# Normalised quantised convolutions followed by a top-two mixture-of-experts feed-forward layer

A Trainium2 kernel in raw Bass, and a series of changes to it. Each change is traced through the code, then its result is given.

The kernel keeps the activations as stripes of 512 columns in SBUF, normalises them, quantises them and convolves them twice, and then routes every token to two experts. GpSimd scatters the token rows by expert into DRAM, and a loop over NT tiles of up to 512 rows runs the experts. In each tile VectorE splits rows into a rounded part and a remainder, TensorE transposes them and forms the hidden products, ScalarE applies SiLU and copies PSUM out, VectorE multiplies the two branches, and TensorE projects back. Result rows are scattered to DRAM, gated and added to the activations. Each engine runs its own program, and counting semaphores such as `mul_rdy`, `w2_rdy`, `split_rdy` and `yr_sb`, several of them given a starting count, order all shared buffers.

## The inputs

The reference program's inputs, by name, type and shape:

~~~text
x: float32 [64, 64, 16, 16]
L0_conv_gamma1: float32 [64]
L0_conv_beta1: float32 [64]
L0_conv_w1: float32 [64, 64, 3, 3]
L0_conv_gamma2: float32 [64]
L0_conv_beta2: float32 [64]
L0_conv_w2: float32 [64, 64, 3, 3]
L0_conv_pat: int32 [3, 3]
L0_ffn_router_w: float32 [8, 64]
L0_ffn_w1: float32 [8, 682, 64]
L0_ffn_w2: float32 [8, 64, 682]
L0_ffn_w3: float32 [8, 682, 64]
~~~

## The kernel

This version passes the check below. Parts that the changes do not touch are left out, as marked.

~~~python
from contextlib import ExitStack
import concourse.bass as bass
from concourse import mybir
ALU = mybir.AluOpType
ACT = mybir.ActivationFunctionType
AX = mybir.AxisListType
F32 = mybir.dt.float32
F32R = mybir.dt.float32r
BF16 = mybir.dt.bfloat16
I32 = mybir.dt.int32
RED_MAX = bass.bass_isa.ReduceOp.max
ROUND = 1.5 * 2.0 ** 23
LEVELS = 15.0
NOT_CHOSEN = -1e30
def conv_moe_kernel(nc, x, gamma1, beta1, w1, gamma2, beta2, w2, pat, router_w, ew1, ew2, ew3, out):
    N, C, H, W = x.shape
    E, HID, _ = ew1.shape
    HW = H * W
    HALF = N // 2
    S = 512
    IMG = S // HW
    NS = HALF * HW // S
    G = S // 128
    GH = 2 * G
    NP = NS // 2
    GP = 2 * GH
    TOK = N * HW
    TAPS = 9
    ROW = C + 2
    T = 512
    TH = T // 2
    REG = TOK + T
    DUMMY = E * REG
    SNAPS = (4, 6, 8, 10, 12, 14, NS)
    FULL = [(2 * TOK * n // NS - E * (T - 1)) // T // 2 * 2 for n in SNAPS]
    AHEAD = SNAPS[0] + 2
    NF = FULL[-1]
    NH = ((2 * TOK - NF * T) // TH + E - 1 + 1) // 2 * 2
    NT = NF + NH // 2
    NPAD = E * (TH // 128)
    HT = HID // 128
    HR = HID - HT * 128
    KT = HT + 1
    WST = (2 * HT + 1) * 128
    LV = len(SNAPS)
# ... lines 46 to 49 left out
    xs = nc.dram_tensor("expert_rows", [E * REG + TH, ROW], F32).ap()
    yout = nc.dram_tensor("result_rows", [2 * TOK, C], F32).ap()
    wsc = nc.dram_tensor("expert_w13", [E * 128, WST], F32).ap()
    w2sc = nc.dram_tensor("expert_w2", [E * 128, KT * C], F32).ap()
    with ExitStack() as ctx:
        def sb(name, shape, dt=F32):
            return ctx.enter_context(nc.sbuf_tensor(name, shape, dt))
        def sem(name):
            return ctx.enter_context(nc.semaphore(name))
        bank = [ctx.enter_context(nc.psum_tensor(f"bank{i}", [128, 512], F32)) for i in range(8)]
# ... lines 60 to 114 left out
        m1 = sb("route_max", [128, GP])
        mm = sb("route_pref", [128, GP])
        oh = sb("one_hot", [128, 2, GP, E])
        chosen = sb("chosen", [128, GP + 1, E], BF16)
# ... lines 119 to 133 left out
        pads = [sb(f"pad_now{u}", [128, 1], I32) for u in range(2)]
        wr = sb("w13_rows", [128, 2, HT, C])
        wt = sb("w13_tail", [128, C])
        wr2 = sb("w2_rows", [C, HID])
        wsp = sb("w13_split", [128, 2 * HT + 1, 2, C], F32R)
        wstk = sb("w13_stacked", [128, WST], F32R)
        w2s = sb("w2_stacked", [128, KT, C])
        wbuf = [[sb(f"w13_{u}", [128, WST], F32R)[:, :] for u in range(2)]]
        w2buf = [[sb(f"w2_{u}", [128, KT, C])[:, :, :] for u in range(2)]]
        wbuf.append([wsp[:, :, :, :].rearrange("p t d c -> p (t d c)"), wstk[:, :]])
        w2buf.append([yb[:, u * KT * C:(u + 1) * KT * C].rearrange("p (k c) -> p k c", k=KT) for u in range(2)])
        free = [0]
        def carve(*shape):
            n = 1
            for d in shape:
                n *= d
            v = cb[:, free[0]:free[0] + n]
            free[0] += n
            assert free[0] <= NS * S
            if len(shape) == 1:
                return v
            names = "abc"[:len(shape)]
            return v.rearrange(f"p ({' '.join(names)}) -> p {' '.join(names)}",
                               **{names[i]: shape[i] for i in range(1, len(shape))})
        xrow = [carve(4, ROW) for u in range(2)]
        hl = [carve(4, 2, C) for u in range(2)]
        sbuf = [carve(T) for u in range(3)]
        hbuf = [carve(T) for u in range(4)]
        second = [carve(4) for u in range(2)]
        ysb = [carve(T) for u in range(2)]
        yrow = [carve(4, C) for u in range(2)]
        dest_all = sb("dest_all", [128, NT, 4], I32)
        destc = [sb(f"dest_now{u}", [128, 4], I32) for u in range(2)]
        xT = [[sb(f"xT_{p}_{u}", [128, T], F32R) for u in range(2)] for p in ("hi_lo", "lo_hi")]
        RING = 4
        yk = [[yb[:, (RING * k + v) * GP * C:(RING * k + v + 1) * GP * C] for v in range(RING)] for k in range(2)]
        x_in = [sem(f"x_in{u}") for u in range(2)]
        small_in = sem("small_in")
        gb_in = sem("gamma_beta_in")
        const_p = sem("const_pool")
# ... lines 174 to 256 left out
        def wait_apart(eng, sem_, value):
            eng.wait_ge(sem_, value)
            eng.sem_inc(passed, 1)
        def stripe(t, s):
            return t[:, bass.ds(s * S, S)]
        def pipelined(eng, front, back, n):
            front(0, 0)
            front(1, 1)
            back(0, 0)
            front(2, 0)
            back(1, 1)
            with eng.Fori(1, n // 2 - 1) as turn:
                i = 2 * turn
                front(i + 1, 1)
                back(i, 0)
                front(i + 2, 0)
                back(i + 1, 1)
            front(n - 1, 1)
            back(n - 2, 0)
            back(n - 1, 1)
        def pairs(eng, step):
            step(0, first=True)
            with eng.Fori(1, NP - 2) as p:
                step(p)
            step(NP - 2, last=2)
            step(NP - 1, last=1)
        def tiles(eng, tile):
            tile(0, 0, (0, 0, 0), first=True)
            tile(1, 1, (0, 0, 0))
            tile(2, 0, (0, 0, 0))
            tile(3, 1, (0, 0, 0))
            with eng.Fori(2, NF // 2 - 1) as pair_:
                j = 2 * pair_
                tile(j, 0, (0, 0, 0))
                tile(j + 1, 1, (0, 0, 0))
            tile(NF - 2, 0, (0, 0, 1))
            tile(NF - 1, 1, (0, 1, 1))
            with eng.Fori(NF // 2, NT // 2 - 1) as pair_:
                j = 2 * pair_
                tile(j, 0, (1, 1, 1))
                tile(j + 1, 1, (1, 1, 1))
            tile(NT - 2, 0, (1, 1, 1), last=2)
            tile(NT - 1, 1, (1, 1, 1), last=1)
# ... lines 300 to 303 left out
        def w_bank(b):
            return bank[6 + b % 2]
# ... lines 306 to 308 left out
        def gate_of(k, p):
            return gate[:, k, bass.ds(2 * p, 2), :].rearrange("p a g -> p (a g)").unsqueeze(2).broadcast_to([128, GP, C])
        NSMALL = 2 + 1 + 1
        block = ctx.enter_context(nc.Block())
        @block.sync
        def _(sp):
# ... lines 315 to 342 left out
            def weights2_in(e):
                sp.dma_start(wr2[:], ew2[bass.ds(e, 1), :, :].rearrange("a c h -> (a c) h")).then_inc(w2_in, 16)
            def weights_out(e):
                sp.dma_start(wsc[bass.ds(e * 128, 128), :], wstk[:].bitcast(F32)).then_inc(w_out, 16)
                sp.dma_start(w2sc[bass.ds(e * 128, 128), :], w2s[:].rearrange("p k c -> p (k c)")).then_inc(w_out, 16)
# ... lines 348 to 360 left out
            def scattered(stripes):
                for u in range(2):
                    sp.wait_ge(scat[u], 16 * 2 * GH * (stripes // 2))
            def load_rows(j, u, two=0):
                sp.wait_ge(split_rdy, j + 1)
                n = T >> two
                for i in range(1 + two):
                    at = tmap[0:1, two, bass.ds(2 * j - 2 * NF + i if two else j, 1)]
                    src = sp.value_load(at, min_val=0, max_val=DUMMY if two else DUMMY - T)
                    sp.dma_start(xrow[u][:, 2 * i:2 * i + n // 128, :],
                                 xs[bass.ds(src, n), :].rearrange("(p g) c -> p g c", g=n // 128)
                                 ).then_inc(xr_in[i][u], 16)
            def load_weights(j, u, two=0, first=False):
                for i in range(1 + two):
                    at = tmap[0:1, 2 + two, bass.ds(2 * j - 2 * NF + i if two else j, 1)]
                    exp = sp.value_load(at, min_val=0, max_val=(E - 1) * 128)
                    if not first and i == 0:
                        sp.wait_ge(h1_rdy, KT * j - KT)
                    sp.dma_start(wbuf[i][u].bitcast(F32), wsc[bass.ds(exp, 128), :]).then_inc(wt_in[i][u], 16)
                    if not first and i == 0:
                        sp.wait_ge(w2_rdy, KT // 2 * j - KT // 2 + 2)
                    sp.dma_start(w2buf[i][u].rearrange("p k c -> p (k c)"), w2sc[bass.ds(exp, 128), :]
                                 ).then_inc(wt_in[i][u], 16)
# ... lines 384 to 412 left out
            def results(p, v):
                sp.wait_ge(fin_rdy, 2 * p + 2)
                for k in range(2):
                    sp.dma_start(yk[k][v].rearrange("q (i n) -> q i n", i=2),
                                 yout[bass.ds(p * 4 * S + k * TOK, 4 * S), :]
                                 .rearrange("(i q g) c -> q i (g c)", i=2, g=GH)).then_inc(yk_in[v], 16)
# ... lines 419 to 423 left out
        def _(pool):
            def made(ins, n=[0]):
                n[0] += 1
                ins.then_inc(p_step, 1)
                pool.wait_ge(p_step, n[0])
# ... lines 429 to 450 left out
            P = nc.gpsimd
# ... lines 452 to 468 left out
            def stage(s, u):
                wait_apart(pool, slot_rdy, s + 1)
                if not isinstance(s, int) or s >= 2:
                    wait_apart(pool, scat[u], (s - u) * 128)
                nc.gpsimd.tensor_copy(rows[u][:], rows_all[:, bass.ds(s, 1)].rearrange("p a g r -> p (a g r)"))
                nc.gpsimd.tensor_copy(slot[u][:], slot_all[:, bass.ds(s, 1)].rearrange("p a k -> p (a k)")
                                      ).then_inc(staged, 1)
                wait_apart(pool, staged, s + 1)
            def scatter(u, k, groups=range(GH)):
                for g in groups:
                    nc.gpsimd.indirect_dma_start(
                        xs, bass.IndirectOffsetOnAxis(ap=slot[u][:, k * GH + g:k * GH + g + 1], axis=0),
                        rows[u][:, g * ROW:g * ROW + ROW], None).then_inc(scat[u], 16)
            def scatter_stripe(s, u):
                stage(s, u)
                scatter(u, 0)
                scatter(u, 1)
# ... lines 486 to 491 left out
            def scatter_y(j, u):
                wait_apart(pool, yr_sb, j + 3)
                for g in range(4):
                    nc.gpsimd.indirect_dma_start(
                        yout, bass.IndirectOffsetOnAxis(ap=destc[u][:, g:g + 1], axis=0),
                        yrow[u][:, g, :], None, bounds_check=2 * TOK - 1, oob_is_err=False
                    ).then_inc(y_out[u], 16)
# ... lines 499 to 506 left out
            def four_tiles(j, s, u):
                stage(s, u)
                for i in range(4):
                    scatter(u, i // 2, range(i % 2 * G, i % 2 * G + G))
                    scatter_y(j + i, i % 2)
# ... lines 512 to 520 left out
            def pads_and_tiles(n, j):
                for v in range(2):
                    scatter_pad(n + 2 * v, 0)
                    scatter_pad(n + 2 * v + 1, 1)
                    scatter_y(j + v, v)
# ... lines 526 to 532 left out
            def gate2(p, v):
                pool.wait_ge(yk_in[v], (p - v) * (32 // RING) + 32)
                y = yk[1][v].rearrange("p (g c) -> p g c", g=GP)
                nc.gpsimd.tensor_tensor(y, y, gate_of(1, p), ALU.mult).then_inc(g2_rdy, 1)
# ... lines 537 to 541 left out
        def _(act):
# ... lines 543 to 547 left out
            def square(p, v):
                for u in range(2):
                    s = 2 * p + u
                    act.wait_ge(cen_rdy, s + 1)
                    if u == 0:
                        act.wait_ge(var_rdy, p + 1)
                    nc.scalar.activation(sq[:, u, :], cen_ps[v][u][:], ACT.Square).then_inc(sq_rdy, 1)
                    nc.scalar.activation(stripe(yb, s), cen_ps[v][u][:], ACT.Copy).then_inc(y_cen, 1)
            def sd(p, v):
                act.wait_ge(sd_rdy, 2 * p + 1)
                nc.scalar.activation(st[:, 1, :], st[:, 0, :], ACT.Sqrt).then_inc(sd_rdy, 1)
            pipelined(act, square, sd, NP)
            def affine(l, s, u):
                act.wait_ge(qp_rdy, s + l * NS + 1)
                nc.scalar.activation(qt[u][:], stripe(cb if l else yb, s), ACT.Relu,
                                     bias=aff[:, l, 1:2], scale=aff[:, l, 0:1]).then_inc(q_rdy, 1)
            def keep_conv1(s, u):
                act.wait_ge(cv_rdy, s + 3)
                nc.scalar.activation(stripe(cb, s), conv_ps[u][:], ACT.Copy).then_inc(c1_rdy, 1)
            act.wait_ge(bva_rdy, 1)
            nc.scalar.activation(bt[:, 0, 1:2], bt[:, 0, 0:1], ACT.Sqrt).then_inc(bsd_rdy, 1)
# ... lines 569 to 573 left out
            def squares(p):
                for u in range(2):
                    s = 2 * p + u
                    act.wait_ge(x1_rdy, s + 3)
                    nc.scalar.activation(stripe(xb, s), x1[u][:], ACT.Copy).then_inc(x1_kept, 1)
                for u in range(2):
                    act.wait_ge(rT_rdy, 2 * p + u + 1)
                    nc.scalar.activation(sq[:, u, :], rT_ps[u][:], ACT.Square).then_inc(rs_rdy, 1)
            def route(p, first=False, last=0):
                act.wait_ge(rsd_rdy, 2 * p + 1)
                nc.scalar.activation(st[:, 1, :], st[:, 0, :], ACT.Sqrt).then_inc(rsd_rdy, 1)
                if not last:
                    for u in range(2):
                        affine(1, 2 * p + 4 + u, u)
                if not first:
                    wait_apart(act, w_out, 32 * p)
                for b in range(3):
                    n = min(512, WST - 512 * b)
                    act.wait_ge(wt_ps, 4 * p + b + 1)
                    nc.scalar.activation(wstk[:, 512 * b:512 * b + n], w_bank(b)[:, 0:n],
                                         ACT.Copy).then_inc(wt_sb, 1)
                act.wait_ge(wt_ps, 4 * p + 4)
                nc.scalar.activation(w2s[:, 0:HT, :].rearrange("p k c -> p (k c)"), w_bank(3)[:, 0:HT * C],
                                     ACT.Copy)
                nc.scalar.activation(w2s[0:HR, HT, :], w_bank(3)[0:HR, HT * C:KT * C],
                                     ACT.Copy).then_inc(wt_sb, 1)
                if last != 1:
                    squares(p + 1)
            for s in range(4):
                affine(1, s, s % 2)
            squares(0)
            pairs(act, route)
            act.wait_ge(ex_go, 1)
            nc.scalar.activation(lg[:], lg[:], ACT.Exp).then_inc(ex_rdy, 1)
            nc.scalar.activation(top2[:], top2[:], ACT.Exp).then_inc(ex_rdy, 1)
            nc.scalar.activation(silu_first[:], half_col[:, 0:1], ACT.Silu)
            def silu(j, k):
                m = 128 if k < HT else HR
                act.wait_ge(h1_rdy, KT * j + k + 1)
                nc.scalar.activation(sbuf[k % 3][0:m, :], h1_ps[k % 3][0:m, :], ACT.Silu).then_inc(silu_rdy, 1)
            def copy_xT(j, u, part):
                if part == 0:
                    act.wait_ge(xt_rdy, j + 1)
                    nc.scalar.activation(xT[0][u][:], turn_ps[:], ACT.Copy)
                    nc.scalar.activation(xT[1][u][0:C, :], turn_ps[C:2 * C, :], ACT.Copy)
                else:
                    nc.scalar.activation(xT[1][u][C:2 * C, :], turn_ps[0:C, :], ACT.Copy).then_inc(xt_sb, 1)
            def copy_y(j, u):
                act.wait_ge(w2_rdy, KT // 2 * j + KT // 2 + 2)
                act.wait_ge(ro_rdy, j + 1)
                nc.scalar.activation(ysb[u], y_ps[:], ACT.Copy).then_inc(y_sb, 1)
            def tile(j, u, two, first=False, last=0):
                if not first:
                    copy_y(j - 1, 1 - u)
                if last != 1:
                    copy_xT(j + 1, 1 - u, 0)
                silu(j, 2)
                if last != 1:
                    copy_xT(j + 1, 1 - u, 1)
                for k in range(3, KT):
                    silu(j, k)
                if last != 1:
                    silu(j + 1, 0)
                    silu(j + 1, 1)
            copy_xT(0, 0, 0)
            copy_xT(0, 0, 1)
            silu(0, 0)
            silu(0, 1)
            tiles(act, tile)
            copy_y(NT - 1, 1)
            def store(p):
                act.wait_ge(o_rdy, 2 * p + 6)
                for h in range(2):
                    act.dma_start(outv[h, bass.ds(p, 1)].rearrange("a c i p -> (a c) i p"),
                                  xb[64 * h:64 * h + 64, bass.ds(2 * S * p, 2 * S)]
                                  .rearrange("c (i p) -> c i p", i=2 * IMG)).then_inc(o_out, 16)
            with act.Fori(0, NP) as p:
                store(p)
        @block.vector
        def _(dve):
            class Chain:
                base = 0
                def begin(self, n=0, per=0):
                    self.at, self.k, self.per = n, 0, per
                    return self
                def __call__(self, ins, *between):
                    self.k += 1
                    ins.then_inc(self.sem, 1)
                    for work in between:
                        work()
                    dve.wait_ge(self.sem, self.base + self.at * self.per + self.k)
                def end(self):
                    assert self.k == self.per, self.k
            def chain(name):
                c = Chain()
                c.sem = sem(name)
                return c
            V = nc.vector
            one = chain("vector_straight").begin()
            dve.sem_inc(o_rdy, 4)
            for s_ in (qp_rdy, x1_rdy, split_rdy, yr_sb):
                dve.sem_inc(s_, 2)
            dve.sem_inc(mul_rdy, 3)
            for s_ in (rn_rdy, ch_rdy, y_rdy):
                dve.sem_inc(s_, 1)
# ... lines 679 to 689 left out
            dve.wait_ge(const_p, 1)
            one(V.tensor_tensor(centre[:], ident[:], same_half[:], ALU.subtract))
            one(V.tensor_tensor(fold[:], ident[:, 0:C], ident[:, C:2 * C], ALU.add))
            for h in range(2):
# ... lines 694 to 712 left out
            def spread(p, v):
                c = ln.begin(p, 5)
                dve.wait_ge(var_rdy, p + 2)
                V.tensor_scalar(st[:, 0, :], var_ps[v][:, 0:GP], 1e-6, None, ALU.add).then_inc(sd_rdy, 1)
                dve.wait_ge(sd_rdy, 2 * p + 2)
                rstd(c)
                dve.wait_ge(bc_rdy, 2 * p + 2)
                V.tensor_copy(wide[:], st[:, 2, :].unsqueeze(2).broadcast_to([128, GP, C])).then_inc(rstd_rdy, 1)
                c.end()
            def norm(p, v):
                for u in range(2):
                    s = 2 * p + u
                    dve.wait_ge(bc_rdy, s + 3)
                    dve.wait_ge(y_cen, s + 1)
                    V.tensor_tensor(stripe(yb, s), stripe(yb, s), bc_ps[u][:], ALU.mult).then_inc(y_rdy, 1)
                for u in range(2):
                    s = 2 * p + u
                    dve.wait_ge(y_rdy, s + 2)
                    V.bn_stats(bn[:, 0, bass.ds(s, 1), :].rearrange("p a n -> p (a n)"), stripe(yb, s))
            dve.wait_ge(wma_rdy, 1)
            V.reciprocal(wrec[:], wrec[:]).then_inc(wrec_rdy, 1)
            pipelined(dve, spread, norm, NP)
            dve.wait_ge(zero_p, 1)
            for k in range(2):
                dve.wait_ge(wT_rdy, k + 1)
                turned = w_bf[:, 0:TAPS * C].rearrange("p (t c) -> p t c", t=TAPS)
                V.tensor_copy(wblk[0:64, k, :, 0:64], turned[0:64])
                V.tensor_copy(wblk[64:128, k, :, 64:128], turned[64:128]).then_inc(wb_rdy, 1)
            dve.wait_ge(rT2, 1)
            V.tensor_copy(rwt[0:64, 0:E], bank[7][0:64, 0:E])
            V.tensor_copy(rwt[64:128, E:2 * E], bank[7][64:128, 0:E]).then_inc(rwt_rdy, 1)
            def batch_norm(l, of):
                one(V.bn_aggr(mv[:, l, :], bn[:, l].rearrange("p s n -> p (s n)")))
                V.tensor_copy(mv2[:, l, 0:1], mv[:, l, 0:1])
                V.scalar_tensor_tensor(mv2[:, l, 1:2], mv[:, l, 0:1], mv[:, l, 0:1], mv[:, l, 1:2],
# ... lines 748 to 752 left out
                one(V.tensor_tensor(t[:, 0:1], mean, mean, ALU.mult))
                one(V.tensor_tensor(t[:, 0:1], m2_, t[:, 0:1], ALU.subtract))
                V.tensor_scalar(t[:, 0:1], t[:, 0:1], of * of, 1e-5, ALU.mult, ALU.add).then_inc(bva_rdy, 1)
                dve.wait_ge(bsd_rdy, l + 1)
# ... lines 757 to 764 left out
                V.scalar_tensor_tensor(aff[:, l, 1:2], gb[:, 2 * l + 1:2 * l + 2], LEVELS, t[:, 3:4],
                                       ALU.mult, ALU.subtract).then_inc(aff_rdy, 1)
            q_chain = chain("vector_quant")
            def quant_round(l, s, u):
                dve.wait_ge(q_rdy, s + l * NS + 1)
                V.tensor_scalar(qt[u][:], qt[u][:], LEVELS, ROUND, ALU.min, ALU.add).then_inc(q_chain.sem, 1)
            def quant_pad(l, s, u):
                dve.wait_ge(q_chain.sem, s + l * NS + 1)
                dve.wait_ge(cv_rdy, s + l * NS + 1)
                V.tensor_scalar(qpad[u][:, :, 1:H + 1, 1:W + 1],
                                qt[u][:].rearrange("p (i a b) -> p i a b", i=IMG, a=H), -ROUND, None,
                                ALU.add).then_inc(qp_rdy, 1)
            def quantise(l, s, u):
                quant_round(l, s, u)
                quant_pad(l, s, u)
            b_chain = chain("vector_conv1_stats")
            def stats1(s, u):
                dve.wait_ge(c1_rdy, s + 3)
                c = b_chain.begin(s, 1)
                c(V.bn_stats(bn[:, 1, bass.ds(s, 1), :].rearrange("p a n -> p (a n)"), stripe(cb, s)))
                c.end()
# ... lines 786 to 800 left out
            def of_pair(t, p):
                v = t[:, bass.ds(2 * p, 2)]
                return v.rearrange("p a g e -> p (a g) e") if len(t.shape) == 4 else v.rearrange("p a g -> p (a g)")
            def route(p, first=False, last=0):
                c = r_chain.begin(p, 21)
                wideof = lambda a, n: a.unsqueeze(2).broadcast_to([128, a.shape[1], n])
# ... lines 807 to 809 left out
                def high():
                    dve.wait_ge(w_in, 64 * p + 64)
                    V.tensor_copy(wsp[:, 0:2 * HT, 0, :], wr_)
                    V.tensor_copy(wsp[:, 2 * HT, 0, :], wt[:]).then_inc(ws_rdy, 1)
                def low(n):
                    def work():
                        dve.wait_ge(ws_rdy, 2 * p + 1)
                        a = slice(4 * n, min(4 * n + 4, 2 * HT))
                        ins = V.tensor_tensor(wsp[:, a, 1, :], wr_[:, a], wsp[:, a, 0, :].bitcast(F32), ALU.subtract)
                        if 4 * n + 4 >= 2 * HT:
                            V.tensor_tensor(wsp[:, 2 * HT, 1, :], wt[:], wsp[:, 2 * HT, 0, :].bitcast(F32), ALU.subtract
                                            ).then_inc(ws_rdy, 1)
                    return work
                def norm_rows(u):
                    def work():
                        rows_s = rows_all[:, bass.ds(2 * p + u, 1)].rearrange("p a g r -> p (a g) r")
                        ins = V.tensor_tensor(rows_s[:, :, 0:C], rT_ps[u][:].rearrange("p (g c) -> p g c", c=C),
                                              wideof(st[:, 2, GH * u:GH * u + GH], C), ALU.mult)
                        if u == 1:
                            ins.then_inc(rn_rdy, 1)
# ... lines 830 to 876 left out
            pairs(dve, route)
            V.memset(mm[:], 0.0).then_inc(ex_go, 1)
            for level, n in enumerate(SNAPS):
                one(V.tensor_copy(counts[:, level, :], bases[:, n // 2 - 1, :]))
# ... lines 881 to 892 left out
            Z = LV * E
            def less_before(out_, of):
# ... lines 895 to 897 left out
                while step < n:
                    one(V.tensor_tensor(run[:, 1 - at, Z:Z + n], run[:, at, Z:Z + n],
                                        run[:, at, Z - step:Z - step + n], ALU.add))
                    step, at = 2 * step, 1 - at
                one(V.tensor_tensor(out_, of, run[:, at, Z:Z + n], ALU.subtract))
            less_before(flat(tmp), flat(tiles_of))
            def place(a_, in_t, less_, n_of, start, rows_, reg, exps, col):
                one(V.tensor_scalar(a_, less_, tile_no[:, 0:1], None, ALU.add))
                one(V.tensor_tensor(in_t, a_, n_of, ALU.is_lt))
                one(V.scalar_tensor_tensor(in_t, a_, 0.0, in_t, ALU.is_ge, ALU.mult))
                one(V.scalar_tensor_tensor(a_, a_, float(rows_), start, ALU.mult, ALU.add))
                one(V.tensor_tensor(a_, a_, reg, ALU.add))
                one(V.tensor_tensor(a_, a_, in_t, ALU.mult))
# ... lines 911 to 914 left out
                one(V.tensor_reduce(tcol[:, 2 + col:3 + col], in_t, AX.X, ALU.add))
            one(V.tensor_scalar(begin, begin, float(T), None, ALU.mult))
            place(flat(a), flat(in_), flat(tmp), flat(tiles_of), flat(begin), T, flat(region[:]),
                  flat(expert_no[:]), 0)
            V.tensor_copy(twide[:, 0, :], tcol[:, 2:3].broadcast_to([128, 128])).then_inc(map_rdy, 1)
            dve.wait_ge(mapT_rdy, 1)
            V.tensor_scalar(expert_of[:, 0, :], bank[5][:, 128:256], -1.0, float(E), ALU.mult, ALU.add)
            V.tensor_copy(tmap[:, 0, :], bank[5][0:1, 0:128])
            V.tensor_scalar(tmap[:, 2, :], bank[5][0:1, 128:256], 128.0, None, ALU.mult).then_inc(tmap_rdy, 1)
            rest, first, nh, ah, inh, less = (th[:, k] for k in range(6))
            one(V.tensor_scalar(first, tmp[:, LV - 1, :], float(NF), 0.0, ALU.add, ALU.max))
            one(V.tensor_tensor(first, first, tiles_of[:, LV - 1, :], ALU.min))
            one(V.scalar_tensor_tensor(first, first, float(T), begin[:, LV - 1, :], ALU.mult, ALU.add))
            one(V.tensor_tensor(rest, cnt[:, LV - 1, :], first, ALU.subtract))
            one(V.tensor_scalar(nh, rest, TH / 2 - 0.5, 1.0 / TH, ALU.add, ALU.mult))
            one(V.tensor_scalar(nh, nh, ROUND, -ROUND, ALU.add, ALU.add))
            less_before(less, nh)
            place(ah, inh, less, nh, first, TH, region[:, 0, :], expert_no[:, 0, :], 1)
            one(V.tensor_scalar(tcol[:, 4:5], tcol[:, 4:5], -float(DUMMY), float(DUMMY), ALU.mult, ALU.add))
            V.tensor_tensor(tcol[:, 1:2], tcol[:, 1:2], tcol[:, 4:5], ALU.add)
            V.tensor_copy(twide[:, 1, :], tcol[:, 3:4].broadcast_to([128, 128])).then_inc(map_rdy, 1)
            dve.wait_ge(mapT_rdy, 2)
            V.tensor_scalar(expert_of[:, 1, :], bank[5][:, 384:512], -1.0, float(E), ALU.mult, ALU.add)
            V.tensor_copy(tmap[:, 1, :], bank[5][0:1, 256:384])
            V.tensor_scalar(tmap[:, 3, :], bank[5][0:1, 384:512], 128.0, None, ALU.mult).then_inc(tmap_rdy, 1)
            d_chain = chain("vector_split")
            def split(j, u, two=0):
                c = d_chain.begin(j, 2)
                dve.wait_ge(xr_in[0][u], (j - u) * 8 + 16)
                if two:
                    dve.wait_ge(xr_in[1][u], (j - NF - u) * 8 + 16)
                if not isinstance(j, int) or j >= 2:
                    dve.wait_ge(xt_rdy, j - 1)
                xr = xrow[u][:, :, 0:C]
                n = 4 >> two
                for i in range(1 + two):
                    at = bass.ds(2 * j - 2 * NF + i if two else j, 1)
                    ins = V.tensor_scalar(second[u][:, n * i:n * i + n], xrow[u][:, n * i:n * i + n, C + 1],
                                          expert_of[:, two, at], float(TOK), ALU.not_equal, ALU.mult)
                c(ins)
                V.tensor_tensor(dest_all[:, bass.ds(j, 1), :].rearrange("p a g -> p (a g)"), second[u][:],
                                xrow[u][:, :, C], ALU.add)
                c(V.tensor_copy(hl[u][:, :, 0, :].bitcast(F32R), xr))
                V.tensor_tensor(hl[u][:, :, 1, :], xr, hl[u][:, :, 0, :], ALU.subtract).then_inc(split_rdy, 1)
                c.end()
            def hidden(j, u, k):
                n = KT * j + k
                m = 128 if k < HT else HR
                dve.wait_ge(silu_rdy, n + 1)
                if k < HT:
                    dve.wait_ge(h3_rdy, HT * j + k + 1)
                    h3 = h3_ps[k % 3][:]
                else:
                    h3 = h1_ps[k % 3][TAIL3:TAIL3 + HR, :]
                dve.wait_ge(w2_rdy, KT // 2 * j + k // 2 + 1)
                V.tensor_tensor(hbuf[(2 * u + k) % 4][0:m, :], sbuf[k % 3][0:m, :], h3, ALU.mult).then_inc(mul_rdy, 1)
            def rows_out(j, u):
                dve.wait_ge(ro_rdy, j + 3)
                if not isinstance(j, int) or j >= 2:
                    dve.wait_ge(y_out[u], (j - u) * 32)
                V.tensor_copy(destc[u][:], dest_all[:, bass.ds(j, 1), :].rearrange("p a g -> p (a g)"))
                V.tensor_reduce(yrow[u], turn_ps[:].rearrange("p (g h c) -> p g c h", g=4, h=2), AX.X, ALU.add
                                ).then_inc(yr_sb, 1)
            def tile(j, u, two, first=False, last=0):
                if not last:
                    split(j + 2, u, two[2])
                for k in range(2, KT):
                    hidden(j, u, k)
                    if k == 4 and not first:
                        rows_out(j - 1, 1 - u)
                if last != 1:
                    hidden(j + 1, 1 - u, 0)
                    hidden(j + 1, 1 - u, 1)
            split(0, 0)
            split(1, 1)
            hidden(0, 0, 0)
            hidden(0, 0, 1)
            tiles(dve, tile)
            rows_out(NT - 1, 1)
            g0, g1 = gate[:, 0], gate[:, 1]
            dve.wait_ge(ex_rdy, 2)
            one(V.tensor_reduce(gsum[:], lg[:], AX.X, ALU.add))
            one(V.reciprocal(g0, gsum[:]))
            one(V.tensor_tensor(g1, top2[:], g0, ALU.mult))
            one(V.scalar_tensor_tensor(gsum[:], g0, 1e-9, g1, ALU.add, ALU.add))
            one(V.reciprocal(gsum[:], gsum[:]))
            for k in range(2):
                ins = V.tensor_tensor(gate[:, k], gate[:, k], gsum[:], ALU.mult)
            ins.then_inc(gate_rdy, 1)
            dve.wait_ge(gate_rdy, 1)
            def gate1(p, v):
                dve.wait_ge(yk_in[v], (p - v) * (32 // RING) + 32)
                y = yk[0][v].rearrange("p (g c) -> p g c", g=GP)
                V.tensor_tensor(y, y, gate_of(0, p), ALU.mult).then_inc(g0_rdy, 1)
            def add(p, v):
                for u in range(2):
                    s = 2 * p + u
                    dve.wait_ge(fin_rdy, s + 9)
                    V.tensor_tensor(stripe(xb, s), stripe(xb, s), fin_ps[v % 2][u][:], ALU.add).then_inc(o_rdy, 1)
            def both(p, v):
                dve.wait_ge(g2_rdy, p + 1)
                dve.wait_ge(g0_rdy, p + 1)
                V.tensor_tensor(yk[0][v], yk[0][v], yk[1][v], ALU.add).then_inc(g1_rdy, 1)
# ... lines 1018 to 1025 left out
        def _(pe):
            mm = nc.tensor.matmul
            pe.sem_inc(fin_rdy, 8)
            for s_ in (bc_rdy, cv_rdy, w2_rdy, ro_rdy):
                pe.sem_inc(s_, 2)
            for s_ in (var_rdy, lg_rdy):
# ... lines 1032 to 1034 left out
            def centred(p, v):
                for u in range(2):
                    s = 2 * p + u
                    pe.wait_ge(x_in[v], (p - v) * 16 + 32)
                    if not isinstance(p, int) or p >= 2:
                        pe.wait_ge(y_cen, s - 3)
                    mm(cen_ps[v][u][:], centre[:], stripe(xb, s), start=True, stop=True).then_inc(cen_rdy, 1)
            def var(p, v):
                pe.wait_ge(sq_rdy, 2 * p + 2)
                for g in range(2 * G):
                    ins = mm(var_ps[v][:, 2 * g:2 * g + 2],
                             sq[:].rearrange("p u n -> p (u n)")[:, 128 * g:128 * g + 128], half_col[:],
                             start=True, stop=True)
                ins.then_inc(var_rdy, 1)
# ... lines 1049 to 1058 left out
            def step(p, v):
                if not isinstance(p, int) or p < NP - 2:
                    centred(p + 2, v)
                if not isinstance(p, int) or p < NP - 1:
                    var(p + 1, 1 - v)
                spread(p)
# ... lines 1065 to 1085 left out
            def pair_up(l):
                pe.wait_ge(agg_rdy, l + 1)
                mm(bank[6][:, 0:2], pair[:], mv2[:, l, :], start=True, stop=True).then_inc(pr_rdy, 1)
            def conv(l, s, u):
                pe.wait_ge(qp_rdy, s + l * NS + 3)
# ... lines 1091 to 1116 left out
            def conv_pair(p):
                for u in range(2):
                    conv(1, 2 * p + u, u)
            def stack_weights(p):
                pe.wait_ge(ws_rdy, 2 * p + 2)
                for b in range(3):
                    if b == 2:
                        pe.wait_ge(wt_sb, 4 * p + 1)
                    for t in range(4 * b, min(4 * b + 4, 2 * HT + 1)):
                        ins = nc.tensor.transpose(w_bank(b)[:, 128 * (t % 4):128 * (t % 4) + 128],
                                                  wsp[:, t, :, :].bitcast(F32).rearrange("p d c -> p (d c)"), ident[:])
                    ins.then_inc(wt_ps, 1)
                pe.wait_ge(w2_in, 16 * p + 16)
                wait_apart(pe, wt_sb, 4 * p + 2)
                w2v = wr2[:, 0:HT * 128].rearrange("c (p t) -> c t p", t=HT)
                for t in range(HT):
                    nc.tensor.transpose(w_bank(3)[:, C * t:C * t + C], w2v[:, t, :], ident[0:C, 0:C])
                nc.tensor.transpose(w_bank(3)[0:HR, C * HT:C * KT], wr2[:, HT * 128:HID],
                                    ident[0:C, 0:C]).then_inc(wt_ps, 1)
            def route(p, first=False, last=0):
                stack_weights(p)
                if last != 1:
                    turn_rows(p + 1)
                pe.wait_ge(ch_rdy, p + 2)
                mm(pos_ps, before[:], chosen[:].rearrange("p g e -> p (g e)"), start=True, stop=False)
                for g in range(GP):
                    n = GP - g
                    ins = mm(pos_ps[:, E * (g + 1):E * (GP + 1)].rearrange("p (g e) -> p g e", e=E), ones_bf[:],
                             chosen[:, g, :].unsqueeze(1).broadcast_to([128, n, E]), start=False, stop=g == GP - 1)
                ins.then_inc(pos_rdy, 1)
                if not last:
                    conv_pair(p + 2)
            conv_pair(0)
            turn_rows(0)
            conv_pair(1)
            pairs(pe, route)
            for i in range(2):
                pe.wait_ge(map_rdy, i + 1)
                mm(bank[5][0:1, 256 * i:256 * i + 128], tcol[:, i:i + 1], ident[:], start=True, stop=True)
                mm(bank[5][:, 256 * i + 128:256 * i + 256], twide[:, i, :], ident[:], start=True, stop=True
                   ).then_inc(mapT_rdy, 1)
            def turn(j, u, first=False):
                pe.wait_ge(split_rdy, j + 3)
                if not first:
                    pe.wait_ge(yr_sb, j)
                for g in range(4):
                    ins = nc.tensor.transpose(turn_ps[:, 128 * g:128 * g + 128],
                                              hl[u][:, g, :, :].rearrange("p d c -> p (d c)"), ident[:])
                ins.then_inc(xt_rdy, 1)
            def up(j, u, k, two=0):
                n = KT * j + k
                if k == 0:
                    pe.wait_ge(wt_in[0][u], (j - u) * 16 + 32)
                    if two:
                        pe.wait_ge(wt_in[1][u], (j - NF - u) * 16 + 32)
                    pe.wait_ge(xt_sb, j + 1)
                pe.wait_ge(mul_rdy, n + 1)
                if k < HT:
                    parts = ((h1_ps, k, h1_rdy), (h3_ps, HT + k, h3_rdy))
                else:
                    parts = ((h1_ps, 2 * HT, h1_rdy),)
                for ps, c, rdy in parts:
                    for i in range(1 + two):
                        rows_ = slice(TH * i, TH * i + (T >> two))
                        for p in range(2):
                            ins = mm(ps[k % 3][:, rows_], wbuf[i][u][:, 128 * c:128 * c + 128], xT[p][u][:, rows_],
                                     start=p == 0, stop=p == 1)
                    ins.then_inc(rdy, 1)
            def down(j, u, k, two=0):
                if k == 0:
                    pe.wait_ge(y_sb, j + 1)
                wait_apart(pe, mul_rdy, KT * j + k + 5)
                for e in range(1 + two):
                    rows_ = slice(TH * e, TH * e + (T >> two))
                    for i in range(k, k + 2):
                        m = 128 if i < HT else HR
                        h = 64 * (i % 2)
                        ins = mm(y_ps[h:h + 64, rows_], w2buf[e][u][0:m, i, :], hbuf[(2 * u + i) % 4][0:m, rows_],
                                 start=i < 2 and e == 0, stop=i >= KT - 2 and e == two)
                ins.then_inc(w2_rdy, 1)
            def rows_out(j, u, last=False):
                pe.wait_ge(y_sb, j + 2)
                if not last:
                    pe.wait_ge(xt_sb, j + 3)
                else:
                    pe.wait_ge(yr_sb, j + 2)
                for g in range(4):
                    ins = nc.tensor.transpose(turn_ps[:, 128 * g:128 * g + 128], ysb[u][:, 128 * g:128 * g + 128],
                                              ident[:])
                ins.then_inc(ro_rdy, 1)
            def tile(j, u, two, first=False, last=0):
                if last != 1:
                    turn(j + 1, 1 - u, first)
                up(j, u, 2, two[0])
                up(j, u, 3, two[0])
                down(j, u, 0, two[0])
                up(j, u, 4, two[0])
                if not first:
                    rows_out(j - 1, 1 - u, last == 1)
                up(j, u, 5, two[0])
                down(j, u, 2, two[0])
                if last != 1:
                    up(j + 1, 1 - u, 0, two[1])
                    up(j + 1, 1 - u, 1, two[1])
                down(j, u, 4, two[0])
            turn(0, 0, True)
            up(0, 0, 0)
            up(0, 0, 1)
            tiles(pe, tile)
            rows_out(NT - 1, 1, True)
            def turn_back(p, v):
                pe.wait_ge(g1_rdy, p + 1)
                pe.wait_ge(o_rdy, 2 * p + 2)
                for u in range(2):
                    for g in range(G):
                        ins = nc.tensor.transpose(fin_ps[v % 2][u][:, 128 * g:128 * g + 128],
                                                  yk[0][v][:, S * u + 128 * g:S * u + 128 * g + 128], ident[:])
                    ins.then_inc(fin_rdy, 1)
            with pe.Fori(0, NP // RING) as turn_:
                for v in range(RING):
                    turn_back(RING * turn_ + v, v)
_INS = ['x', 'L0_conv_gamma1', 'L0_conv_beta1', 'L0_conv_w1', 'L0_conv_gamma2', 'L0_conv_beta2', 'L0_conv_w2',
        'L0_conv_pat', 'L0_ffn_router_w', 'L0_ffn_w1', 'L0_ffn_w2', 'L0_ffn_w3']
def kernel(**inputs):
# ... lines 1241 to 1246 left out
    for name in _INS:
        a = np.ascontiguousarray(inputs[name])
        arrays[f"in_{name}"] = a
        args.append(nc.dram_tensor(f"in_{name}", a.shape, mb.dt.from_np(a.dtype), kind="ExternalInput").ap())
    shape = inputs['x'].shape
    args.append(nc.dram_tensor("out_0", shape, mb.dt.from_np(np.dtype("float32")), kind="ExternalOutput").ap())
# ... lines 1253 to 1256 left out
~~~

## The check

Each version is built for the chip and then run in the instruction-level simulator with its race detector on. The run must end, and the outputs must be finite and agree with the reference within bounds. A version can fail by a data race (a PSUM bank conflict among them), a semaphore race, a deadlock, NaN or inf, wrong values, a read of memory that it has not written, or a refusal by the build. The simulator fills memory that was never written with NaN and refuses most reads of bytes that still belong to an earlier tile.

## Change 1, to the kernel above

~~~diff
--- before.py
+++ after.py
@@ -976,19 +976,14 @@
                 V.tensor_reduce(yrow[u], turn_ps[:].rearrange("p (g h c) -> p g c h", g=4, h=2), AX.X, ALU.add
                                 ).then_inc(yr_sb, 1)
             def tile(j, u, two, first=False, last=0):
+                for k in range(KT):
+                    hidden(j, u, k)
+                    if k == 1 and not first:
+                        rows_out(j - 1, 1 - u)
                 if not last:
                     split(j + 2, u, two[2])
-                for k in range(2, KT):
-                    hidden(j, u, k)
-                    if k == 4 and not first:
-                        rows_out(j - 1, 1 - u)
-                if last != 1:
-                    hidden(j + 1, 1 - u, 0)
-                    hidden(j + 1, 1 - u, 1)
             split(0, 0)
             split(1, 1)
-            hidden(0, 0, 0)
-            hidden(0, 0, 1)
             tiles(dve, tile)
             rows_out(NT - 1, 1)
             g0, g1 = gate[:, 0], gate[:, 1]
~~~

In the VectorE program, `tile` now runs all `KT` `hidden` steps of tile j itself, with `rows_out(j - 1, 1 - u)` after k == 1 and `split(j + 2, ...)` last. Two things are to be checked: whether each `mul_rdy` and `ro_rdy` wait can still be met in the new order of `hidden` and `rows_out`, and whether the later `split` raises `split_rdy` in time for `turn` and `load_rows`.

`dve.sem_inc(mul_rdy, 3)` starts that count at 3, and the `hidden` steps still run in the order KT * j + k, with KT = 6. VectorE's `rows_out(j - 1, 1 - u)` waits for `ro_rdy` at j + 2; the count starts at 2, so TensorE's `rows_out` of tiles 0 to j - 1 must be done. Ahead of that call TensorE's tile j holds `turn(j + 1, ...)`, `up` 2 to 4 and `down(j, u, 0, two[0])`. Their largest `mul_rdy` value is 6j + 5 = 3 + 6j + 2, which is steps 0 and 1 of tile j. Both precede `rows_out` on VectorE, so the wait is met. The call's own waits are for ScalarE copies and, in the last tile, for an earlier `rows_out`; none of these needs a later VectorE step. `up(j, u, 5, two[0])` asks for step 2, which follows freely.

`split_rdy` starts at 2. `turn(j + 1, ...)` waits for j + 4, which is splits 0 to j + 1. `split(j + 1, ...)` ends VectorE's tile j - 1, whose `hidden` steps and `rows_out` wait, directly or through ScalarE, on TensorE calls issued before this `turn`. `load_rows(j + 2, ...)` waits for j + 3, reached by `split(j, ...)` at the end of tile j - 2. Neither wait closes a circle, and the counts guarding `hl`, `hbuf` and `turn_ps` are unchanged.

Verdict: it passes the check.

Result: the version passed the check.

## Change 2, on top of change 1

This one passes the check and is taken as given; later changes start from it.

~~~diff
--- before.py
+++ after.py
@@ -158,7 +158,7 @@
         xrow = [carve(4, ROW) for u in range(2)]
         hl = [carve(4, 2, C) for u in range(2)]
         sbuf = [carve(T) for u in range(3)]
-        hbuf = [carve(T) for u in range(4)]
+        hbuf = [carve(T) for k in range(HT)] + [wide[:].rearrange("p g c -> p (g c)")[:, 0:T]]
         second = [carve(4) for u in range(2)]
         ysb = [carve(T) for u in range(2)]
         yrow = [carve(4, C) for u in range(2)]
@@ -611,13 +611,11 @@
                 m = 128 if k < HT else HR
                 act.wait_ge(h1_rdy, KT * j + k + 1)
                 nc.scalar.activation(sbuf[k % 3][0:m, :], h1_ps[k % 3][0:m, :], ACT.Silu).then_inc(silu_rdy, 1)
-            def copy_xT(j, u, part):
-                if part == 0:
-                    act.wait_ge(xt_rdy, j + 1)
-                    nc.scalar.activation(xT[0][u][:], turn_ps[:], ACT.Copy)
-                    nc.scalar.activation(xT[1][u][0:C, :], turn_ps[C:2 * C, :], ACT.Copy)
-                else:
-                    nc.scalar.activation(xT[1][u][C:2 * C, :], turn_ps[0:C, :], ACT.Copy).then_inc(xt_sb, 1)
+            def copy_xT(j, u):
+                act.wait_ge(xt_rdy, j + 1)
+                nc.scalar.activation(xT[0][u][:], turn_ps[:], ACT.Copy)
+                nc.scalar.activation(xT[1][u][0:C, :], turn_ps[C:2 * C, :], ACT.Copy)
+                nc.scalar.activation(xT[1][u][C:2 * C, :], turn_ps[0:C, :], ACT.Copy).then_inc(xt_sb, 1)
             def copy_y(j, u):
                 act.wait_ge(w2_rdy, KT // 2 * j + KT // 2 + 2)
                 act.wait_ge(ro_rdy, j + 1)
@@ -625,20 +623,11 @@
             def tile(j, u, two, first=False, last=0):
                 if not first:
                     copy_y(j - 1, 1 - u)
-                if last != 1:
-                    copy_xT(j + 1, 1 - u, 0)
-                silu(j, 2)
-                if last != 1:
-                    copy_xT(j + 1, 1 - u, 1)
-                for k in range(3, KT):
+                for k in range(KT):
                     silu(j, k)
                 if last != 1:
-                    silu(j + 1, 0)
-                    silu(j + 1, 1)
-            copy_xT(0, 0, 0)
-            copy_xT(0, 0, 1)
-            silu(0, 0)
-            silu(0, 1)
+                    copy_xT(j + 1, 1 - u)
+            copy_xT(0, 0)
             tiles(act, tile)
             copy_y(NT - 1, 1)
             def store(p):
@@ -966,8 +955,8 @@
                     h3 = h3_ps[k % 3][:]
                 else:
                     h3 = h1_ps[k % 3][TAIL3:TAIL3 + HR, :]
-                dve.wait_ge(w2_rdy, KT // 2 * j + k // 2 + 1)
-                V.tensor_tensor(hbuf[(2 * u + k) % 4][0:m, :], sbuf[k % 3][0:m, :], h3, ALU.mult).then_inc(mul_rdy, 1)
+                dve.wait_ge(w2_rdy, KT // 2 * j + k // 2)
+                V.tensor_tensor(hbuf[k][0:m, :], sbuf[k % 3][0:m, :], h3, ALU.mult).then_inc(mul_rdy, 1)
             def rows_out(j, u):
                 dve.wait_ge(ro_rdy, j + 3)
                 if not isinstance(j, int) or j >= 2:
@@ -1153,7 +1142,7 @@
             def turn(j, u, first=False):
                 pe.wait_ge(split_rdy, j + 3)
                 if not first:
-                    pe.wait_ge(yr_sb, j)
+                    pe.wait_ge(yr_sb, j + 1)
                 for g in range(4):
                     ins = nc.tensor.transpose(turn_ps[:, 128 * g:128 * g + 128],
                                               hl[u][:, g, :, :].rearrange("p d c -> p (d c)"), ident[:])
@@ -1184,15 +1173,14 @@
                 for e in range(1 + two):
                     rows_ = slice(TH * e, TH * e + (T >> two))
                     for i in range(k, k + 2):
-                        m = 128 if i < HT else HR
                         h = 64 * (i % 2)
-                        ins = mm(y_ps[h:h + 64, rows_], w2buf[e][u][0:m, i, :], hbuf[(2 * u + i) % 4][0:m, rows_],
+                        ins = mm(y_ps[h:h + 64, rows_], w2buf[e][u][:, i, :], hbuf[i][:, rows_],
                                  start=i < 2 and e == 0, stop=i >= KT - 2 and e == two)
                 ins.then_inc(w2_rdy, 1)
             def rows_out(j, u, last=False):
                 pe.wait_ge(y_sb, j + 2)
                 if not last:
-                    pe.wait_ge(xt_sb, j + 3)
+                    pe.wait_ge(xt_sb, j + 2)
                 else:
                     pe.wait_ge(yr_sb, j + 2)
                 for g in range(4):
@@ -1200,23 +1188,15 @@
                                               ident[:])
                 ins.then_inc(ro_rdy, 1)
             def tile(j, u, two, first=False, last=0):
+                for k in range(KT):
+                    up(j, u, k, two[0])
+                    if k == 2 and not first:
+                        rows_out(j - 1, 1 - u)
                 if last != 1:
                     turn(j + 1, 1 - u, first)
-                up(j, u, 2, two[0])
-                up(j, u, 3, two[0])
-                down(j, u, 0, two[0])
-                up(j, u, 4, two[0])
-                if not first:
-                    rows_out(j - 1, 1 - u, last == 1)
-                up(j, u, 5, two[0])
-                down(j, u, 2, two[0])
-                if last != 1:
-                    up(j + 1, 1 - u, 0, two[1])
-                    up(j + 1, 1 - u, 1, two[1])
-                down(j, u, 4, two[0])
+                for k in range(0, KT, 2):
+                    down(j, u, k, two[0])
             turn(0, 0, True)
-            up(0, 0, 0)
-            up(0, 0, 1)
             tiles(pe, tile)
             rows_out(NT - 1, 1, True)
             def turn_back(p, v):
~~~

## Change 3, on top of change 2

~~~diff
--- before.py
+++ after.py
@@ -721,6 +721,7 @@
             dve.wait_ge(wma_rdy, 1)
             V.reciprocal(wrec[:], wrec[:]).then_inc(wrec_rdy, 1)
             pipelined(dve, spread, norm, NP)
+            V.memset(hbuf[HT], 0.0)
             dve.wait_ge(zero_p, 1)
             for k in range(2):
                 dve.wait_ge(wT_rdy, k + 1)
@@ -928,7 +929,7 @@
             V.tensor_scalar(tmap[:, 3, :], bank[5][0:1, 384:512], 128.0, None, ALU.mult).then_inc(tmap_rdy, 1)
             d_chain = chain("vector_split")
             def split(j, u, two=0):
-                c = d_chain.begin(j, 2)
+                c = d_chain.begin(j, 1)
                 dve.wait_ge(xr_in[0][u], (j - u) * 8 + 16)
                 if two:
                     dve.wait_ge(xr_in[1][u], (j - NF - u) * 8 + 16)
@@ -943,8 +944,7 @@
                 c(ins)
                 V.tensor_tensor(dest_all[:, bass.ds(j, 1), :].rearrange("p a g -> p (a g)"), second[u][:],
                                 xrow[u][:, :, C], ALU.add)
-                c(V.tensor_copy(hl[u][:, :, 0, :].bitcast(F32R), xr))
-                V.tensor_tensor(hl[u][:, :, 1, :], xr, hl[u][:, :, 0, :], ALU.subtract).then_inc(split_rdy, 1)
+                V.tensor_copy(hl[u], xr.unsqueeze(2).broadcast_to([128, 4, 2, C])).then_inc(split_rdy, 1)
                 c.end()
             def hidden(j, u, k):
                 n = KT * j + k
~~~

The change zeroes `hbuf[HT]` after layer normalisation and makes `split` fill both halves of `hl` by one broadcast copy of `xr`, with one `d_chain` step per tile. Two things are to be checked: whether `second` is complete before `dest_all` is computed under the shorter `d_chain`, and whether the sum `up` accumulates over `xT[0]` and `xT[1]` equals the product of rows and weights.

`c(ins)` puts the chain's increment on the last `tensor_scalar` that fills `second[u]`. With `d_chain.begin(j, 1)` VectorE then waits for j + 1, which is one count for each of tiles 0 to j, before it issues the `dest_all` addition. `c.end()` finds k equal to 1. `second` is therefore complete when it is read.

The weights are stacked in two parts: `wsp[:, t, 0, :]` holds the rounded value and `wsp[:, t, 1, :]` the remainder, and the transposes put them on partitions 0 to 63 and 64 to 127 of `wbuf`. `turn` puts the two halves of `hl` on the same two partition ranges of `turn_ps`. `xT[0]` copies them straight and `xT[1]` copies them swapped. `up` accumulates both passes in one PSUM group.

With halves hi and lo the four products add up to (w_hi + w_lo)(hi + lo) = wx. Now both halves are x, and swapping changes nothing. Each pass gives (w_hi + w_lo)x = wx, and the group ends at 2wx. `h1_ps` and `h3_ps` are both doubled, so `hidden` forms silu(2a) * 2b in place of silu(a) * b, and the expert results are wrong.

Verdict: it gives wrong values.

Result: the version gave wrong values.

~~~text
output 0 (64, 64, 16, 16): relative error 5.051e-01 (under 2e-2 is asked for); farthest at (5, 35, 13, 12): 11.638731002807617 for 2.44284725189209
~~~

## Change 4, on top of change 2

~~~diff
--- before.py
+++ after.py
@@ -721,6 +721,7 @@
             dve.wait_ge(wma_rdy, 1)
             V.reciprocal(wrec[:], wrec[:]).then_inc(wrec_rdy, 1)
             pipelined(dve, spread, norm, NP)
+            V.memset(hbuf[HT], 0.0)
             dve.wait_ge(zero_p, 1)
             for k in range(2):
                 dve.wait_ge(wT_rdy, k + 1)
@@ -955,8 +956,8 @@
                     h3 = h3_ps[k % 3][:]
                 else:
                     h3 = h1_ps[k % 3][TAIL3:TAIL3 + HR, :]
-                dve.wait_ge(w2_rdy, KT // 2 * j + k // 2)
-                V.tensor_tensor(hbuf[k][0:m, :], sbuf[k % 3][0:m, :], h3, ALU.mult).then_inc(mul_rdy, 1)
+                dve.wait_ge(w2_rdy, KT // 2 * j + k // 2 + 1)
+                V.tensor_tensor(hbuf[(2 * u + k) % 4][0:m, :], sbuf[k % 3][0:m, :], h3, ALU.mult).then_inc(mul_rdy, 1)
             def rows_out(j, u):
                 dve.wait_ge(ro_rdy, j + 3)
                 if not isinstance(j, int) or j >= 2:
~~~

The change zeroes `hbuf[HT]` after layer normalisation and makes `hidden` write `hbuf[(2 * u + k) % 4]` after waiting for `w2_rdy` one count higher. Two things are to be checked: whether the raised `w2_rdy` wait can always be met given that `down` follows every `up` of the tile, and whether each `hbuf[i]` that `down` reads holds the product `hidden` made for step i of that tile.

`w2_rdy` starts at 2 and gains 3 per tile. The highest new wait, 3j + 3 at steps 4 and 5, needs `down(j, u, 0)`. Ahead of that `down`, `up(j, u, 5)` asks for `mul_rdy` 6j + 6 = 3 + 6j + 3, which is steps 0 to 2, and these wait for 3j + 2 at most. The raised wait can be met.

In tile 1, u is 1, so steps 0 to 5 write `hbuf` 2, 3, 0, 1, 2, 3. `down(1, 1, 0)` reads `hbuf[0]` and `hbuf[1]` after `mul_rdy` 11; the highest value TensorE has waited for is 12, at `up(1, 1, 5)`, which covers steps 0 to 2. Step 3 writes `hbuf[1]` with count 13, and its `w2_rdy` wait is for 5, which tile 0 alone reaches. Nothing orders that write against the matmul reading `hbuf[1]`: a data race, and neither order gives step 1's product.

Tile 0 has a second fault: `down(0, 0, 4)` reads `hbuf[4]`, which an index modulo 4 never reaches. That spoils values without a race, and values are compared only after the run, so the race is met first.

Verdict: it fails with a data race.

Result: the version failed with a data race.

~~~text
RaceCondition: Single-core race (core 0)
READ(conv1_all) without proper synchronization with prior op WRITE(conv1_all) which is DVE instruction #633, but this READ is only synchronized with DVE instructions through #632.
Prior Instruction I-4387 : DVE TensorTensor wait:S[w2_done]>=5 out=[dt.float32@conv1_all_set+3600:[[8192, 128], [1, 512]]] in=[dt.float32@conv1_all_set+1552:[[8192, 128], [1, 512]], dt.float32@bank3_set:[[512, 128], [1, 512]]] op=AluOpType.mult  update:S[hidden_ready]++1
Current Instruction I-6036 :  PE Matmult out=[dt.float32@bank6_set+32768:[[512, 64], [1, 512]]] in=[dt.float32@conv1_all_set+3600:[[8192, 128], [1, 512]], dt.float32@w2_1_set+64:[[384, 128], [1, 64]]] start_tensor_calc=True stop_tensor_calc=False tile_size=(128, 64) tile_position=(0, 64)  update:S[w2_done]++1
~~~
